# A change to a kernel

A Trainium2 kernel in raw Bass. Each change is traced through the code before it is run; then its result is given, and at the end why.

## The inputs

From the reference program:

~~~python
kernel_name = 'mk_perceiver_d2_seqx_r8_67aae6'
~~~

The reference program's inputs, by name, type and shape:

~~~text
x: float32 [1, 64, 128]
ctx_1024: float32 [1, 6272, 128]
mask_SxS2_ik0: int32 [64, 6272]
L0_xattn_W_q: float32 [128, 1024]
L0_xattn_W_k: float32 [128, 1024]
L0_xattn_W_v: float32 [128, 1024]
L0_xattn_W_o: float32 [1024, 128]
L0_attn_qkv: float32 [384, 128]
L0_attn_wo: float32 [128, 128]
L0_ffn_router_w: float32 [8, 128]
L0_ffn_gate_w: float32 [8, 512, 128]
L0_ffn_up_w: float32 [8, 512, 128]
L0_ffn_down_w: float32 [8, 128, 512]
L1_xattn_Wq: float32 [128, 1024]
L1_xattn_Wk: float32 [128, 1024]
L1_xattn_Wv: float32 [128, 1024]
L1_xattn_Wo: float32 [1024, 128]
L1_xattn_bo: float32 [128]
L1_attn_Wq: float32 [128, 128]
L1_attn_Wk: float32 [128, 128]
L1_attn_Wv: float32 [128, 128]
L1_attn_Wb: float32 [128, 4]
L1_attn_conv_w_q: float32 [128, 4]
L1_attn_conv_w_k: float32 [128, 4]
L1_attn_conv_w_v: float32 [128, 4]
L1_attn_fir_short_w: float32 [4, 32, 5]
L1_attn_fir_long_w: float32 [4, 32, 64]
L1_attn_mlp_w1: float32 [144, 128]
L1_attn_mlp_b1: float32 [128]
L1_attn_mlp_w2: float32 [128, 4]
L1_attn_mlp_b2: float32 [4]
L1_attn_logit_temp: float32 [1]
L1_attn_conv_res_logit: float32 [4]
L1_attn_rms_w: float32 [32]
L1_attn_Wo: float32 [128, 128]
L1_ffn_W_in: float32 [128, 512]
L1_ffn_b_in: float32 [512]
L1_ffn_W_out: float32 [512, 128]
L1_ffn_b_out: float32 [128]
~~~

## The kernel

This version passes the check below. Parts that the changes do not touch are left out, as marked.

~~~python
from contextlib import ExitStack
from functools import partial
import numpy as np
import concourse.bass as bass
from concourse import mybir
P = 128
S = 64
D = 128
H = 16
DK = 64
PAIRS = H // 2
NK = 6272
KT = NK // P
CH = 7
# ... lines 15 to 20 stand in the diff
FT = FF // P
PIECE = EXPERTS * FF // 2
AH, AD = 16, 8
DH, DD = 4, 32
FIR_S, FIR_L, TAPS = 5, 64, 4
# ... lines 26 to 28 left out
G_READY, G_COPIED = {0: 1, 1: 3, 2: 6}, {0: 1, 1: 4, 2: 7}
# ... lines 30 to 34 left out
MASKED = -1e20
# ... lines 36 to 43 left out
STEPS = CH * RT
BUFS, HALF_BUFS = 4, 5
PV_LAG, ADD_LAG = 5, 6
POOL_FROM = 4
TURN_BANKS, PV_BANKS = (4, 5), (6, 7)
# ... lines 49 to 51 left out
AX = mybir.AxisListType.X
F32 = mybir.dt.float32
BF16 = mybir.dt.bfloat16
F16 = mybir.dt.float16
# ... lines 56 to 58 left out
CONST = {}
_at = 0
for _name, _width in [("ident", P), ("ones", P), ("block32", P), ("later", S), ("upto", S), ("head8", DH),
                      ("half", 2), ("pairs", P), ("cos", AD), ("sin", AD), ("head32", DH), ("iota8", EXPERTS),
                      ("tiny", 1), ("w1scale", 1)]:
    CONST[_name] = (_at, _at + _width)
    _at += _width
CONST_W = _at
# ... lines 67 to 72 left out
PARAM_W = _at
def constants():
    t = np.zeros((P, CONST_W), np.float32)
    def put(name, value):
        a, b = CONST[name]
# ... lines 78 to 81 left out
    put("ones", 1.0)
# ... lines 83 to 97 left out
def level_masks():
    t = np.zeros((P, LEVELS, S), np.float32)
    u, at = np.arange(P)[:, None] % S, np.arange(S)[None]
    for level in range(LEVELS):
        t[:, level, :] = ((u >> level) + 1 == (at >> level)) * ((at >> level) % 2 == 1)
    return t
def build(nc, dram):
    with ExitStack() as ctx:
        def sb(name, shape, dt=F32):
            return ctx.enter_context(nc.sbuf_tensor(name, shape, dt))
        sems = {}
        def sem(name):
            if name not in sems:
                sems[name] = ctx.enter_context(nc.semaphore(name))
            return sems[name]
        ps = ctx.enter_context(nc.psum_tensor("ps", [P, 8, 512], F32))
        cst = sb("cst", [P, CONST_W])
        par = sb("par", [P, PARAM_W])
        x = sb("x", [P, D])
        ctxN = sb("ctxN", [P, KT * D])
        ctxT_parts = sb("ctxT_parts", [P, 2 * NK], F16)
# ... lines 119 to 125 stand in the diff
        descale = sb("descale", [P, 2])
        ch_scale = sb("ch_scale", [P, 1])
        ch_back = sb("ch_back", [P, 1])
        u_back = sb("u_back", [P, 1])
        shifted = sb("shifted", [P, CH * RT])
        wq = sb("wq", [P, H * DK])
        wkT = sb("wkT", [P, PAIRS, D])
        w_qT = wq[:].rearrange("p (j d) -> p j d", j=PAIRS)
        w_qk = (w_qT, wkT)
# ... lines 135 to 140 left out
        ctxT_raw = moe[:, 0:NK]
# ... lines 142 to 145 left out
        def C(name, rows=slice(0, P)):
            return cst[rows, CONST[name][0]:CONST[name][1]]
        def W(name, rows=slice(0, P)):
            return par[rows, PARAM[name][0]:PARAM[name][1]]
# ... lines 150 to 163 left out
        GT_parts = sb("GT_parts", [P, 2, RT * P], F16)
        probs = sb("probs", [P, 4, CK])
        scrap = probs[:, 2:4, :].rearrange("p b k -> p (b k)")
        probsT = sb("probsT", [P, BUFS, CK])
        halves = sb("halves", [P, HALF_BUFS, 2, CK], F16)
        probsT_parts = probsT[:].rearrange("p b k -> p (b k)").bitcast(F16).rearrange("p (b h k) -> p b h k", b=4, h=2)
        negmax = sb("negmax", [P, (CH + 1) * RT])
        alpha = sb("alpha", [P, CH * RT])
        chunksum = sb("chunksum", [P, CH * RT])
        den = sb("den", [P, RT])
        rden = sb("rden", [P, RT])
        U = sb("U", [P, RT, D])
        GT = U
        UT = sb("UT", [P, RT, P])
        def mask_raw(c):
            if c < MASK_SLOTS:
                return moe[:, NK + c * CK:NK + (c + 1) * CK].bitcast(I32)
            return UT[:].rearrange("p r c -> p (r c)")[:, 0:CK].bitcast(I32)
        OT = sb("OT", [P, PAIRS, 2, S])
        QT = OT[:, 0:4, :, :].rearrange("p j a s -> p (j a) s")
# ... lines 184 to 228 left out
        X = late(P, 2, DD + S)
# ... lines 230 to 265 left out
        D_GIVEN = {"qk": 1, "v": 2, "norm": 3, "short": 4, "a": 5, "gram": 6, "vb": 7, "b": 8, "u": 9, "o": 10, "long": 11,
                   "sturned": 12, "hidden": 13, "gate": 14, "mturned": 15, "y": 16}
# ... lines 268 to 274 stand in the diff
                eng.wait_ge(sem("ld_" + name), 16 * DMAS[name])
        WEIGHTS_AT = {24: ("in1", w_qT, "wqT1"), 27: ("in1", wkT[:], "wkT1"), 30: ("out0", wv[:], "wv0"),
                      33: ("out0", wo[:], "wo0"), 36: ("ffn", win[:], "win"), 38: ("ffn", wout[:], "wout"),
                      40: ("small_attn", a_w[:], "a_w"), 42: ("delta", d_w[:], "d_w"), 44: ("delta", w1s[:], "w1s")}
# ... lines 279 to 298 left out
        def turned(L, n, ago=0):
            k = dma_index(L, n) - ago
            return sem(f"turned{k % HALF_BUFS}"), 16 * (k // HALF_BUFS + 1)
        @block.sync
        def _(sp):
# ... lines 304 to 310 stand in the diff
                part = slice(i * PIECE, (i + 1) * PIECE)
                for name, at in (("gateT", 0), ("upT", 1), ("downT", 2)):
                    sp.dma_start(moe[:, (2 * at + i) * PIECE:(2 * at + i + 1) * PIECE],
                                 dram[name][:, part]).then_inc(sem("ld_experts"), 16)
            def turn_ctx(c):
                part = slice(2 * c * CK, 2 * (c + 1) * CK)
                sp.wait_ge(sem("ctxT_ready"), c + 1)
                sp.dma_start_transpose(ctxN_parts[:, part].rearrange("p (t d) -> p t d", d=P),
                                       ctxT_parts[:, part]).then_inc(sem(f"ctxN{c % 2}"), 16)
            def turn(L, n):
                if on_pe(L, n):
                    return
                sp.wait_ge(*lower_of(L, n))
                if n >= BUFS:
                    sp.wait_ge(sem("pv_done"), L * STEPS + n - BUFS + 1)
                sp.dma_start_transpose(probsT_parts[:, n % BUFS, :, :].rearrange("p h (k r) -> p (h k) r", r=P),
                                       halves_of(L, n).rearrange("p h k -> p (h k)")).then_inc(turned(L, n)[0], 16)
            for c in range(CH):
                keys = slice(c * CK, (c + 1) * CK)
                sp.dma_start(ctxT_raw[:, keys], dram["ctxT"][:, keys]).then_inc(sem(f"ld_ctxT{c}"), 16)
            for c in range(4):
                load_mask(c)
            turn_ctx(0)
# ... lines 334 to 339 stand in the diff
                    turn_ctx(n // RT + 1)
                if n in WEIGHTS_AT:
                    name, t, src = WEIGHTS_AT[n]
                    load(name, t, src)
            sp.wait_ge(sem("ctxT_ready"), CH)
            sp.wait_ge(sem("mask_ready"), CH)
            load_experts(0)
            load_experts(1)
            sp.wait_ge(sem("y_ready"), 1)
            load("out1", wv[:], "wv1")
            load("out1", wo[:], "wo1")
            for n in range(STEPS):
                turn(1, n)
            load("conv", conv_w.rearrange("p i k d -> p (i k d)"), "conv")
            load("conv", levels.rearrange("p l t -> p (l t)"), "levels")
            load("fir", fir_short.rearrange("p k d -> p (k d)"), "fir_short")
            load("fir", fir_long.rearrange("p k h d -> p (k h d)"), "fir_long")
            sp.wait_ge(sem("result"), 1)
            sp.dma_start(dram["out"], out_s).then_inc(sem("stored"), 16)
            sp.wait_ge(sem("stored"), 16)
        def flash_pe(pe, L):
            base = L * STEPS
            def score(n):
                c, r, b = n // RT, n % RT, n % 2
                if n >= 2:
                    pe.wait_ge(sem("negmax_ready"), base + n - 1)
                if n == RT // 2:
# ... lines 367 to 373 stand in the diff
                                        ctxT_parts[:, keys:keys + width], start=(g_part == 0 and c_part == 0),
                                        stop=(g_part == 1))
                ins.then_inc(sem("scores_ready"), 1)
            def turn(n):
# ... lines 378 to 381 left out
                for t in range(TC):
                    ins = pe.transpose(ps[:, turn_banks(n)[t // 4], t % 4 * P:(t % 4 + 1) * P],
                                       probs[:, n % BUFS, t * P:(t + 1) * P], ident)
# ... lines 385 to 387 left out
            def pv(n):
                c, b, bank = n // RT, n % BUFS, PV_BANKS[n % len(PV_BANKS)]
# ... lines 390 to 398 left out
                for p_part, c_part in ((0, 0), (0, 1), (1, 0)):
                    for k in range(TC):
                        at = 2 * c * CK + c_part * CK + k * D
                        ins = pe.matmul(ps[:, bank, 0:D], probsT_parts[:, b, p_part, k * P:(k + 1) * P],
                                        ctxN_parts[:, at:at + D], start=(p_part == 0 and c_part == 0 and k == 0),
                                        stop=(p_part == 1 and k == TC - 1))
# ... lines 405 to 416 stand in the diff
                if 1 <= i < STEPS - 2 and on_pe(L, i - 1):
# ... lines 418 to 422 left out
                else:
                    stay_warm(pe, 7, 2)
# ... lines 425 to 428 left out
        def flash_act(act, L):
            base = L * STEPS
            def exps(n):
                if n >= RT:
                    act.wait_ge(sem("negmax_ready"), base + n + 1)
                    act.activation(alpha[:, n:n + 1], negmax[:, n:n + 1], ACT.Exp,
                                   bias=negmax[:, n + RT:n + RT + 1], scale=-1.0)
                act.wait_ge(sem("shifted"), base + n + 1)
                act.activation(probs[:, n % BUFS, :], probs[:, n % BUFS, :], ACT.Exp, bias=shifted[:, n:n + 1],
                               scale=-1.0, accum_out=chunksum[:, n:n + 1]).then_inc(sem("exp_done"), 1)
            def upper(n):
# ... lines 440 to 442 left out
                act.copy(halves_of(L, n)[:, 0, :], probs[:, n % BUFS, :]).then_inc(sem("upper_done"), 1)
            def turned_upper(n):
# ... lines 445 to 450 left out
                act.copy(probsT_parts[:, n % BUFS, 0, 4 * P:CK],
                         ps[:, turn_banks(n)[1], 0:CK - 4 * P]).then_inc(sem("p_upper"), 1)
            for i in range(STEPS + 2):
# ... lines 454 to 459 stand in the diff
                if i >= 2 and on_pe(L, i - 2):
                    turned_upper(i - 2)
        def lower(eng, L, n):
            eng.wait_ge(sem("upper_done"), dma_index(L, n) + 1)
            eng.tensor_tensor(halves_of(L, n)[:, 1, :], probs[:, n % BUFS, :], halves_of(L, n)[:, 0, :],
                              ALU.subtract).then_inc(lower_of(L, n)[0], 1)
        def flash_dve(dve, L, aside={}):
            base = L * STEPS
            def maximum(n):
                b = n % 2
                dve.wait_ge(sem("scores_ready"), base + n + 1)
                if L == 0 and n % RT == 0:
                    dve.wait_ge(sem("mask_ready"), n // RT + 1)
# ... lines 473 to 479 left out
                if L == 0:
                    added = maskb[:, n // RT * CK:(n // RT + 1) * CK]
                else:
                    added = zero[:].broadcast_to([P, CK])
                scored = ps[:, 2 * b:2 * b + 2, :].rearrange("p h k -> p (h k)")[:, 0:CK]
                dve.tensor_tensor_reduce(out=probs[:, n % BUFS, :], in0=scored, in1=added,
                                         scale=descale[:, L:L + 1], scalar=negmax[:, n:n + 1], op0=ALU.add,
                                         op1=ALU.min, accum_out=negmax[:, n + RT:n + RT + 1]).then_inc(
# ... lines 488 to 491 left out
            def add(n):
# ... lines 493 to 501 left out
                dve.scalar_tensor_tensor(U[:, r, :], U[:, r, :], alpha[:, n:n + 1],
                                         ps[:, PV_BANKS[n % len(PV_BANKS)], 0:D], ALU.mult, ALU.add).then_inc(
                    sem("u_added"), 1)
            def invert(r):
                dve.wait_ge(sem("den_added"), base + (CH - 1) * RT + r + 1)
                dve.reciprocal(rden[:, r:r + 1], den[:, r:r + 1]).then_inc(sem("den_inverted"), 1)
            def turned_lower(n):
                for part, (a, w) in enumerate(((0, 4 * P), (4 * P, CK - 4 * P))):
                    dve.wait_ge(sem("p_upper"), 2 * pe_index(L, n) + part + 1)
                    dve.tensor_tensor(probsT_parts[:, n % BUFS, 1, a:a + w], ps[:, turn_banks(n)[part], 0:w],
                                      probsT_parts[:, n % BUFS, 0, a:a + w], ALU.subtract).then_inc(sem("p_lower"), 1)
            for i in range(STEPS + ADD_LAG):
# ... lines 514 to 521 left out
                if i >= ADD_LAG:
                    add(i - ADD_LAG)
                    if i - ADD_LAG >= (CH - 1) * RT:
                        invert((i - ADD_LAG) % RT)
# ... lines 526 to 538 stand in the diff
            seq(dve.reciprocal(ch_scale[:], whole))
            dve.wait_ge(sem("ch_back"), 1)
            dve.tensor_tensor(squares[:, 2:3], ch_back[:], ch_back[:], ALU.mult).then_inc(sem("squares"), 1)
            dve.tensor_scalar(ch_scale[:], ch_scale[:], CTX_SCALE, None, ALU.mult).then_inc(sem("ch_scale"), 1)
            dve.tensor_scalar(u_back[:], whole, 1.0 / CTX_SCALE, None, ALU.mult).then_inc(sem("ch_back"), 1)
# ... lines 544 to 551 stand in the diff
            b = bound[:, L, :]
            seq(dve.tensor_copy(b[:, 0:3], total))
# ... lines 554 to 559 left out
        def scale_g_dve(dve, seq, L):
# ... lines 561 to 563 left out
            dve.tensor_scalar(g_scale[:, L:L + 1], b[:, 4:5], ch_back[:], HALF_SCALE, ALU.mult,
                              ALU.mult).then_inc(sem("g_scale"), 1)
            dve.wait_ge(sem("g_scale"), L + 1)
            return b[:, 4:5]
        def descale_dve(dve, seq, L, kappa):
            seq(dve.reciprocal(descale[:, L:L + 1], kappa))
            seq(dve.tensor_scalar(descale[:, L:L + 1], descale[:, L:L + 1], -(DK ** -0.5), None, ALU.mult))
# ... lines 571 to 591 left out
            pool.wait_ge(sem("ln_var"), i + 1)
            pool.tensor_tensor(rstd[rows], veps[rows], pows[rows, 0:1], ALU.pow).then_inc(sem("ln_rstd"), 1)
# ... lines 594 to 599 stand in the diff
            pe.wait_ge(sem("ln_xn"), i + 1)
            if i < 4:
# ... lines 602 to 604 left out
            if i < 5:
                stay_warm(pe, 2, 2 if i else 1)
        def fold_q_pe(pe, i, src):
            if i == 0:
                for j in range(PAIRS):
# ... lines 610 to 617 stand in the diff
                            rows, half = slice(par_ * DK, (par_ + 1) * DK), par_ ^ swap
                            j, col = 4 * half + k, k * P + par_ * S
                            ins = pe.matmul(ps[:, 4 + half, col:col + S], wkT[rows, j, :], QT[rows, j, :],
                                            start=True, stop=True)
                            if swap == 0 and k == PAIRS // 2 - 1:
                                ins.then_inc(sem("q_ready"), 1)
# ... lines 624 to 630 stand in the diff
                return
            for half in range(2):
                fold_half_pe(pe, i, src, half)
        def fold_half_pe(pe, i, src, half):
            for k in range(PAIRS // 2):
                bank = 6 if i == 1 and half == k == 0 else 4 + half
                for par_ in range(2):
                    for side in range(2):
                        rows, col = slice(side * S, (side + 1) * S), k * P + par_ * S
                        ins = pe.matmul(ps[rows, bank, col:col + S], w_qk[par_][:, 4 * half + k, rows], src[:, 0:S],
                                        start=True, stop=True)
                if bank == 6:
                    ins.then_inc(sem("g_ready"), 1)
            ins.then_inc(sem("g_ready"), 1)
        def fold_weights_pe(pe):
            for j in range(PAIRS):
                for par_ in range(2):
                    rows = slice(par_ * DK, (par_ + 1) * DK)
                    ins = pe.matmul(ps[:, QK_BANKS[par_][j // 4], j % 4 * D:(j % 4 + 1) * D], w_qT[rows, j, :],
                                    wkT[rows, j, :], start=True, stop=True)
            ins.then_inc(sem("w_folded"), 1)
        def fold_weights_act(act):
            act.wait_ge(sem("w_folded"), 1)
            for par_ in range(2):
                for half in range(2):
                    act.copy(w_qk[par_][:, 4 * half:4 * half + 4, :].rearrange("p j d -> p (j d)"),
# ... lines 657 to 667 stand in the diff
                ctxT_first_dve(dve, 0)
# ... lines 669 to 701 stand in the diff
                act.wait_ge(sem("q_ready"), 1)
                act.copy(QT[:, 4:8, :].rearrange("p j s -> p (j s)"), ps[:, 1, 0:4 * S]).then_inc(
                    sem("q_copied"), 1)
# ... lines 705 to 723 stand in the diff
            for j in range(PAIRS):
                if i == 2:
# ... lines 726 to 779 left out
        def turn_u_pe(pe, L, tiles):
            for r in tiles:
                pe.wait_ge(sem("u_scaled"), L * RT + r + 1)
                bank = 0 if r == RT - 1 else 4 + r // 4
                col = 0 if r == RT - 1 else r % 4 * P
                ins = pe.transpose(ps[:, bank, col:col + P], U[:, r, :], ident)
# ... lines 786 to 791 left out
        def turn_u_act(act, L):
            def scale(r):
                act.wait_ge(sem("den_inverted"), L * RT + r + 1)
                act.wait_ge(sem("u_added"), L * STEPS + (CH - 1) * RT + r + 1)
                act.activation(U[:, r, :], U[:, r, :], ACT.Copy, scale=rden[:, r:r + 1]).then_inc(sem("u_scaled"), 1)
            def copy(half, a, b):
                act.wait_ge(sem("u_turned"), 3 * L + half + 1)
                act.activation(UT[:, a:b, :].rearrange("p r c -> p (r c)"), ps[:, 4 + half, 0:(b - a) * P], ACT.Copy,
                               scale=u_back[:]).then_inc(sem("ut_copied"), 1)
            for r in range(RT - 2):
                scale(r)
            act.wait_ge(sem("ch_back"), 2)
            copy(0, 0, 4)
            scale(RT - 2)
            scale(RT - 1)
            copy(1, 4, RT - 1)
# ... lines 808 to 821 stand in the diff
            project_pe(pe, 0, 0)
            loaded(pe, "in1")
# ... lines 824 to 826 left out
            loaded(pe, "small_attn")
# ... lines 828 to 830 left out
            stay_warm(pe, 6, 6)
# ... lines 832 to 834 left out
            stay_warm(pe, 6, 6)
# ... lines 836 to 843 left out
            stay_warm(pe, 6, 22)
# ... lines 845 to 865 left out
            loaded(pe, "par", "experts")
            pe.matmul(ps[:, 0, 0:EXPERTS], xnT[:], W("router"), start=True, stop=True).then_inc(sem("m_logits"), 1)
            def gate_up(e):
                if e >= 4:
                    pe.wait_ge(sem("m_h"), e - 3)
                for i, w in enumerate((gateT, upT)):
                    for f in range(FT):
                        for side in range(2):
                            at = (e * FT + f) * P + side * S
                            col = (i * FT + f) * S
                            ins = pe.matmul(ps[side * S:(side + 1) * S, GATE_BANKS[e % 4], col:col + S],
                                            w[:, at:at + S], xnT[:, 0:S], start=True, stop=True)
# ... lines 878 to 887 left out
            pe.matmul(ps[:, 1, 2 * D:2 * D + 3], C("ones"), squares[:, 2:5], start=True, stop=True)
# ... lines 889 to 891 left out
            pe.matmul(ps[:, 1, 0:2 * EXPERTS], C("ones", slice(0, S)), rt16[0:S, :], start=True,
# ... lines 893 to 899 left out
            stay_warm(pe, 4, 4)
# ... lines 901 to 906 left out
            loaded(pe, "out1")
            project_pe(pe, 1, 1)
            stay_warm(pe, 6, 3)
            pe.wait_ge(sem("o1_ready"), 1)
            pe.matmul(ps[:, 7, 0:S], o1, C("pairs")[:, 0:S], start=True, stop=True).then_inc(sem("o1_turned"), 1)
            stay_warm(pe, 6, 2)
            pe.wait_ge(sem("o1T_ready"), 1)
            fold_q_pe(pe, 2, o1T)
            stay_warm(pe, 6, 1)
# ... lines 916 to 922 stand in the diff
                        ins = pe.matmul(ps[rows, 3 - half, k * S:(k + 1) * S], GT[:, half * RT // 2 + k, rows], o1T,
# ... lines 924 to 929 left out
            stay_warm(pe, 6, 8)
# ... lines 931 to 948 left out
            def conv(i, bank, col):
                for k in range(TAPS):
                    for side in range(2):
                        rows = slice(side * S, (side + 1) * S)
                        ins = pe.matmul(ps[rows, bank, col:col + S], conv_w[:, i, k, rows], xpad[:, k + 1:k + 1 + S],
                                        start=(k == 0), stop=(k == TAPS - 1))
                return ins
            def conv_twice(i, bank):
                for side in range(2):
                    channels = slice(side * S, (side + 1) * S)
                    for k in range(TAPS):
                        for later in range(2):
                            at = side ^ later
                            ins = pe.matmul(ps[at * S:(at + 1) * S, bank, side * (S + 1):(side + 1) * (S + 1)],
# ... lines 963 to 965 left out
            def fir(first, last):
                for k in range(first, last):
# ... lines 968 to 972 left out
            def by_head(bank, left, right):
# ... lines 974 to 1007 left out
            for k in range(FIR_S):
                for side in range(2):
                    rows = slice(side * S, (side + 1) * S)
                    at = FIR_L - FIR_S + k
# ... lines 1012 to 1059 left out
            pe.matmul(ps[:, 5, 0:8], C("ones", slice(0, 1)), W("b2", slice(0, 1)).unsqueeze(1).broadcast_to([1, 2, 4]),
# ... lines 1061 to 1067 left out
            stay_warm(pe, 0, 14)
# ... lines 1069 to 1078 left out
            for i, rows in enumerate((tokens, slice(0, P))):
# ... lines 1080 to 1087 left out
                stay_warm(pe, 2, 5) if i == 0 else stay_warm(pe, 1, 7)
# ... lines 1089 to 1103 left out
        def _(pool):
# ... lines 1105 to 1110 left out
            pool.memset(alpha[:, 0:RT], 0.0)
            pool.memset(den[:], 0.0).then_inc(sem("cleared"), 1)
# ... lines 1113 to 1119 stand in the diff
            pool.wait_ge(sem("cleared"), 3)
            norm_pool(pool, 0)
            def mask(c):
                pool.wait_ge(sem(f"ld_mask{c}"), 16)
                pool.tensor_scalar(maskb[:, c * CK:(c + 1) * CK], mask_raw(c), 0.0, MASKED, ALU.is_equal,
                                   ALU.mult).then_inc(sem("mask_ready"), 1)
            def ctxT_upper(c):
                raw = ctxT_raw[:, c * CK:(c + 1) * CK]
                pseq(pool.tensor_tensor(raw, raw, ch_scale[:].broadcast_to([P, CK]), ALU.mult))
                pseq(pool.tensor_copy(ctxT_parts[:, 2 * c * CK:(2 * c + 1) * CK], raw))
            def ctxT_lower(c):
                pool.tensor_tensor(ctxT_parts[:, (2 * c + 1) * CK:(2 * c + 2) * CK], ctxT_raw[:, c * CK:(c + 1) * CK],
# ... lines 1132 to 1142 stand in the diff
                if not on_pe(0, n) and not on_vector(0, n):
                    lower(pool, 0, n)
                if n == 2:
                    mask(1)
                c, part = 2 + (n - POOL_FROM) // 6, (n - POOL_FROM) % 6
                if n >= POOL_FROM and c < CH:
                    if part == 0:
                        ctxT_upper(c)
                    if part == 2:
                        ctxT_lower(c)
                    if part == 4:
# ... lines 1154 to 1166 left out
            for i in range(1, 5):
                if i == 2:
# ... lines 1169 to 1171 left out
                    pool.memset(U[:], 0.0).then_inc(sem("cleared"), 1)
# ... lines 1173 to 1175 left out
                if i == 3:
                    pool.wait_ge(sem("m_down"), EXPERTS // 2)
                    for n in range(STEPS):
                        if not on_pe(1, n) and not on_vector(1, n):
                            lower(pool, 1, n)
# ... lines 1181 to 1186 stand in the diff
                    loaded(pool, "delta", "conv")
                    pool.wait_ge(sem("o1T_ready"), 1)
# ... lines 1189 to 1194 left out
        def _(act):
            steps = [0]
            def seq(ins):
                steps[0] += 1
# ... lines 1199 to 1205 stand in the diff
            turn_u_act(act, 0)
            project_act(act, 0)
            fold_weights_act(act)
            act.wait_ge(sem("w_qk_ready"), 4)
            seq(act.activation(scrap[:, 0:PAIRS * D], wq[:], ACT.Square, accum_out=squares[:, 3:4]))
            act.activation(scrap[:, 0:PAIRS * D], wkT[:].rearrange("p j d -> p (j d)"), ACT.Square,
                           accum_out=squares[:, 4:5]).then_inc(sem("squares"), 1)
# ... lines 1213 to 1222 left out
            loaded(act, "par")
            seq(act.activation(tmpp[:, 0:1], W("temp"), ACT.Abs))
            seq(act.activation(tmpp[:, 1:2], tmpp[:, 0:1], ACT.Exp, scale=-1.0))
# ... lines 1226 to 1233 left out
            act.activation(sres[:, 1, :], W("res"), ACT.Exp, scale=-1.0).then_inc(sem("d_early"), 1)
            loaded(act, "delta")
            act.activation(w1s[:], w1s[:], ACT.Copy, scale=C("w1scale", slice(0, 16))).then_inc(sem("d_early"), 1)
# ... lines 1237 to 1262 left out
            act.activation(tb, ps[:, 1, 3 * S:4 * S], ACT.Tanh, scale=0.5).then_inc(sem("d_act"), 1)
# ... lines 1264 to 1286 left out
            act.activation(gsm, gsm, ACT.Exp, scale=rtemp[:]).then_inc(sem("d_gexp"), 1)
            for f in range(FT):
                act.wait_ge(sem("f_hidden"), f + 1)
                ins = act.activation(hid[:, f, :], ps[:, 3 + f, 0:S], ACT.Gelu,
                                     bias=par[:, PARAM["b_in"][0] + f:PARAM["b_in"][0] + f + 1])
            ins.then_inc(sem("f_gelu"), 1)
        @block.vector
        def _(dve):
            steps = [0]
            def seq(ins):
                steps[0] += 1
                ins.then_inc(sem("dve_step"), 1)
# ... lines 1299 to 1305 stand in the diff
            turn_u_dve(dve, 0)
# ... lines 1307 to 1312 stand in the diff
            r1, r2 = rot1.rearrange("p (h d) -> p h d", d=AD), rot2.rearrange("p (h d) -> p h d", d=AD)
            hd = AD // 2
# ... lines 1315 to 1330 left out
            def normalise(exp_name, name):
                dve.wait_ge(sem(exp_name), 1)
                seq(dve.tensor_reduce(ssum[:], sm, AX, ALU.add))
# ... lines 1334 to 1336 left out
            for half in range(2):
# ... lines 1338 to 1340 left out
                seq(dve.scalar_tensor_tensor(sm[:, rs, :], sc, 0.0, C("later").unsqueeze(1).broadcast_to([P, 4, S]),
                                             ALU.is_equal, ALU.max))
                seq(dve.scalar_tensor_tensor(sm2[:, rs, :], sm[:, rs, :], NEVER, sc, ALU.mult, ALU.add))
                dve.tensor_reduce(smx[:, rs], sm2[:, rs, :], AX, ALU.max, negate=True).then_inc(sem("a_max"), 1)
            for half in range(2):
                rs = slice(4 * half, 4 * half + 4)
                dve.wait_ge(sem("a_exp"), half + 1)
                seq(dve.tensor_reduce(ssum[:, rs], sm[:, rs, :], AX, ALU.add))
# ... lines 1349 to 1357 left out
            dve.tensor_reduce(nlog[:], ps[:, 0, 0:EXPERTS], AX, ALU.max, negate=True).then_inc(sem("m_nlog"), 1)
# ... lines 1359 to 1362 left out
            for k in range(2):
                dve.tensor_scalar(chosen[:, k, :], C("iota8"), topf[:, k:k + 1], None, ALU.is_equal)
# ... lines 1365 to 1393 left out
            seq(dve.tensor_scalar(pair_coef[:, 0, :], sides[:, 0, :], C("half")[:, 0:1], None, ALU.mult))
            seq(dve.scalar_tensor_tensor(pair_coef[:, 1, :], sides[:, 1, :], C("half")[:, 1:2], pair_coef[:, 0, :],
                                         ALU.mult, ALU.add))
# ... lines 1397 to 1500 left out
            def square_sums(b, i):
                dve.wait_ge(sem("d_squares"), i)
                dve.tensor_reduce(stat(b, 3), heads_of(sqs, b), AX, ALU.add).then_inc(sem("d_l2"), 1)
# ... lines 1504 to 1526 left out
            for b, name, bank in ((2, "o", 2), (3, "long", 7)):
                dve.wait_ge(sem("d_given"), D_GIVEN[name])
                dve.tensor_copy(br[:, b, :], ps[:, bank, 0:S]).then_inc(sem("d_brcopied"), 1)
# ... lines 1530 to 1560 left out
            dve.tensor_reduce(oms[:], osq, AX, ALU.add).then_inc(sem("d_msq"), 1)
# ... lines 1562 to 1587 left out
def kernel(**inputs):
# ... lines 1589 to 1593 left out
    par = {
# ... lines 1595 to 1600 left out
    def tiles(w):
# ... lines 1602 to 1643 left out
    dram, feed = {}, {}
    for name, v in arrays.items():
        v = np.ascontiguousarray(v)
        feed[f"in_{name}"] = v
        dram[name] = nc.dram_tensor(f"in_{name}", v.shape, mybir.dt.from_np(v.dtype), kind="ExternalInput").ap()
    dram["out"] = nc.dram_tensor("out", (D, S), F32, kind="ExternalOutput").ap()
# ... lines 1650 to 1652 left out
~~~

## The check

Each version is built for the chip and then run in the instruction-level simulator with its race detector on. The run must end, and the outputs must be finite and agree with the reference within bounds. A version can fail by a data race, a semaphore race, a deadlock, NaN or inf, wrong values, a read of memory that it has not written, or a refusal by the build. The simulator fills memory that was never written with NaN and refuses most reads of bytes that still belong to an earlier tile. The race detector takes semaphore waits and drains, with what follows from them, as order. Queue order serves between TensorE's matmuls and transposes, except in the row-tile case below; on another engine it does not order a compute instruction's write after an earlier compute instruction's read, whatever the distance. It also counts as data races, when nothing orders them, two engines on one PSUM bank and 32-partition quadrant, reads included; two matmuls from different row tiles of one tiling mode into one bank and quadrant; and two Pool instructions in which different Q7 cores both read or both write the same 16 partitions, the cores being counted from each operand's start partition. A wait on an engine's compute instruction covers its earlier compute instructions. Most reads of SBUF or PSUM bytes last written under another tensor's name are refused, padding included.

## Change 1, to the kernel above

~~~diff
--- before.py
+++ after.py
@@ -15,6 +15,8 @@
 TC = KT // CH
 CK = TC * P
 HALF = CK // 2
+FIRST_KEYS = (slice(0, 4 * P), slice(4 * P, CK))
+MASK_PART = 320
 RT = H * S // P
 EXPERTS = 8
 FF = 512
@@ -119,7 +121,7 @@
         maskb = sb("maskb", [P, NK], BF16)
         ctxN_parts = ctxN[:].bitcast(F16)
         zero = sb("zero", [P, 1], BF16)
-        ch_amax = sb("ch_amax", [P, CH + 2])
+        ch_amax = sb("ch_amax", [P, CH + 3])
         squares = sb("squares", [P, 5])
         bound = sb("bound", [P, 2, 5])
         g_scale = sb("g_scale", [P, 2])
@@ -268,7 +270,7 @@
         D_ACT = {"qk": 1, "v": 2, "tanh": 3, "root": 4}
         D_DVE = {"sq": 1, "kbeta": 2, "kscaled": 3, "r": 4, "qhat": 5, "bm": 6}
         D_EARLY = {"res": 1, "w1": 2}
-        DMAS = {"x": 1, "cst": 1, "par": 1, "in0": 2, "out0": 2, "in1": 2, "out1": 2, "small_attn": 1, "experts": 6,
+        DMAS = {"x": 1, "cst": 1, "par": 2, "in0": 1, "wkT0": 1, "out0": 2, "in1": 2, "out1": 2, "small_attn": 1, "experts": 6,
                 "delta": 2, "ffn": 2, "conv": 2, "fir": 2}
         def loaded(eng, *names):
             for name in names:
@@ -304,7 +306,8 @@
             def load(name, dst, src):
                 sp.dma_start(dst, dram[src]).then_inc(sem("ld_" + name), 16)
             load("x", x[:], "x")
-            load("cst", cst[:], "cst")
+            first = CONST["ones"][1]
+            sp.dma_start(cst[:, 0:first], dram["cst"][:, 0:first]).then_inc(sem("ld_cst"), 16)
             def load_mask(c):
                 sp.dma_start(mask_raw(c), dram["mask"][:, c * CK:(c + 1) * CK]).then_inc(sem(f"ld_mask{c}"), 16)
             def load_experts(i):
@@ -334,6 +337,7 @@
             for c in range(4, CH):
                 load_mask(c)
             load("par", par[:], "par")
+            sp.dma_start(cst[:, first:], dram["cst"][:, first:]).then_inc(sem("ld_par"), 16)
             for n in range(STEPS):
                 turn(0, n)
                 if n % RT == 3 and n // RT + 1 < CH:
@@ -367,7 +371,23 @@
                     pe.wait_ge(sem("g_copied"), G_COPIED[L + 1] - 1)
                 if r == 0 and L == 0:
                     pe.wait_ge(sem("ctxT_ready"), c + 1)
-                for h, (at, width) in enumerate(((0, 4 * P), (4 * P, CK - 4 * P))):
+                halves_at = tuple(enumerate(((0, 4 * P), (4 * P, CK - 4 * P))))
+                if n == 0:
+                    pe.wait_ge(sem("g_first"), L + 1)
+                    for g_part, c_part in ((0, 0), (0, 1), (1, 0)):
+                        if L == 0 and (g_part, c_part) == (0, 1):
+                            pe.wait_ge(sem("ctxT_ready"), 1)
+                        if g_part:
+                            pe.wait_ge(sem("g_copied"), G_COPIED[L])
+                        for h, (at, width) in halves_at:
+                            if L == 0 and g_part == c_part == 0:
+                                pe.wait_ge(sem("ctxT_upper"), h + 1)
+                            keys = c_part * CK + at
+                            ins = pe.matmul(ps[:, h, 0:width], GT_parts[:, g_part, 0:P], ctxT_parts[:, keys:keys + width],
+                                            start=(g_part == 0 and c_part == 0), stop=(g_part == 1))
+                    ins.then_inc(sem("scores_ready"), 1)
+                    return
+                for h, (at, width) in halves_at:
                     for g_part, c_part in ((0, 0), (0, 1), (1, 0)):
                         keys = 2 * c * CK + c_part * CK + at
                         ins = pe.matmul(ps[:, 2 * b + h, 0:width], GT_parts[:, g_part, r * P:(r + 1) * P],
@@ -405,12 +425,11 @@
                 ins.then_inc(sem("pv_done"), 1)
             if L == 1:
                 fold_half_pe(pe, 1, xnT, 0)
-            pe.wait_ge(sem("g_copied"), G_COPIED[L])
             score(0)
+            pe.wait_ge(sem("g_copied"), G_COPIED[L] + 1)
+            score(1)
             if L == 1:
                 fold_half_pe(pe, 1, xnT, 1)
-            pe.wait_ge(sem("g_copied"), G_COPIED[L] + 1)
-            score(1)
             for i in range(STEPS + PV_LAG):
                 if i + 2 < STEPS:
                     score(i + 2)
@@ -454,6 +473,7 @@
                 if i < STEPS:
                     exps(i)
                 if i == 0:
+                    g_upper_act(act, L)
                     upper(0)
                 if 2 <= i <= STEPS and not on_pe(L, i - 1):
                     upper(i - 1)
@@ -526,13 +546,14 @@
         def channel_max_dve(dve, chunks):
             for c in chunks:
                 dve.wait_ge(sem(f"ld_ctxT{c}"), 16)
-                dve.tensor_reduce(ch_amax[:, c:c + 1], ctxT_raw[:, c * CK:(c + 1) * CK], AX, ALU.max,
+                width = HALF if c == CH - 1 else CK
+                dve.tensor_reduce(ch_amax[:, c:c + 1], ctxT_raw[:, c * CK:c * CK + width], AX, ALU.max,
                                   apply_absolute_value=True).then_inc(sem("ch_max"), 1)
         def channel_scales_dve(dve, seq):
-            whole = ch_amax[:, CH + 1:CH + 2]
-            dve.wait_ge(sem("ch_max"), CH)
+            whole = ch_amax[:, CH + 2:CH + 3]
+            dve.wait_ge(sem("ch_max"), CH + 1)
             dve.wait_ge(sem("zeroed"), 1)
-            seq(dve.tensor_reduce(whole, ch_amax[:, 0:CH + 1], AX, ALU.max))
+            seq(dve.tensor_reduce(whole, ch_amax[:, 0:CH + 2], AX, ALU.max))
             seq(dve.tensor_scalar(whole.bitcast(I32), whole.bitcast(I32), EVEN_EXPONENT, None, ALU.bitwise_and))
             dve.tensor_scalar(ch_back[:], whole, 1.0 / (CTX_SCALE * HALF_SCALE), None,
                               ALU.mult).then_inc(sem("ch_back"), 1)
@@ -544,8 +565,8 @@
             dve.wait_ge(sem("ch_scale"), 1)
         def ctxT_first_dve(dve, half):
             dve.wait_ge(sem("ctxT_upper"), half + 1)
-            keys = slice(half * HALF, (half + 1) * HALF)
-            dve.scalar_tensor_tensor(ctxT_parts[:, CK + half * HALF:CK + (half + 1) * HALF], ctxT_raw[:, keys],
+            keys = FIRST_KEYS[half]
+            dve.scalar_tensor_tensor(ctxT_parts[:, CK + keys.start:CK + keys.stop], ctxT_raw[:, keys],
                                      ch_scale[:], ctxT_parts[:, keys], ALU.mult,
                                      ALU.subtract).then_inc(sem("ctxT_ready" if half else "ctxT_lower"), 1)
         def bound_dve(dve, seq, L, total):
@@ -594,6 +615,10 @@
         def stay_warm(pe, bank, k):
             for _ in range(k):
                 pe.matmul(ps[:, bank, 0:P], ident, ident, start=True, stop=True)
+        def keep_busy(pe, k):
+            for _ in range(k):
+                pe.matmul(ps[:, 6, :], U[:, 0, :].bitcast(F16)[:, 0:P],
+                          U[:].rearrange("p r d -> p (r d)").bitcast(F16)[:, 0:4 * P], start=True, stop=True)
         def norm_pe(pe, i):
             if i:
                 stay_warm(pe, 2, WARM[i])
@@ -610,8 +635,9 @@
                     ins = pe.matmul(ps[:, j // 4, j % 4 * S:(j % 4 + 1) * S], wq[:, j * P:(j + 1) * P], src[:, 0:S],
                                     start=True, stop=True)
                 ins.then_inc(sem("q_ready"), 1)
-                stay_warm(pe, 6, 2)
+                keep_busy(pe, 2)
                 pe.wait_ge(sem("q_copied"), 2)
+                loaded(pe, "wkT0")
                 for swap in range(2):
                     for k in range(PAIRS // 2):
                         for par_ in range(2):
@@ -624,7 +650,7 @@
                     if swap == 0:
                         pe.wait_ge(sem("q_ready"), 3)
                 ins.then_inc(sem("g_ready"), 2)
-                stay_warm(pe, 6, 7)
+                keep_busy(pe, 6)
                 pe.wait_ge(sem("squares"), 2)
                 pe.matmul(ps[:, 7, 2 * D:2 * D + 3], C("ones"), squares[:, 0:3], start=True,
                           stop=True).then_inc(sem("bound_summed"), 1)
@@ -657,11 +683,11 @@
                              ps[:, QK_BANKS[par_][half], :]).then_inc(sem("w_qk_ready"), 1)
         def fold_q_dve(dve, seq, i):
             if i == 0:
-                channel_max_dve(dve, (0, 2))
+                channel_max_dve(dve, (0,))
                 dve.wait_ge(sem("q_ready"), 1)
                 dve.tensor_copy(QT[:, 0:4, :].rearrange("p j s -> p (j s)"), ps[:, 0, 0:4 * S]).then_inc(
                     sem("q_copied"), 1)
-                channel_max_dve(dve, (3, 6))
+                channel_max_dve(dve, (2, 3, 4, 6))
                 channel_scales_dve(dve, seq)
                 dve.wait_ge(sem("bound_summed"), 1)
                 bound_dve(dve, seq, 0, ps[:, 7, 2 * D:2 * D + 3])
@@ -669,33 +695,34 @@
                 ctxT_first_dve(dve, 1)
             if i < 2:
                 kappa = scale_g_dve(dve, seq, i)
-                for tiles in (slice(0, P), slice(P, 4 * P)):
-                    first = tiles.start == 0
-                    bank = 6 if i == 1 and first else 4
-                    dve.wait_ge(sem("g_ready"), G_READY[i] + (i == 1 and not first))
-                    seq(dve.tensor_scalar(GT_parts[:, 0, tiles], ps[:, bank, tiles], g_scale[:, i:i + 1], None,
-                                          ALU.mult))
-                    g_lower_dve(dve, i, tiles, bank)
-                    if first:
-                        descale_dve(dve, seq, i, kappa)
+                tile, bank = slice(0, P), 6 if i == 1 else 4
+                dve.wait_ge(sem("g_ready"), G_READY[i])
+                dve.tensor_scalar(GT_parts[:, 0, tile], ps[:, bank, tile], g_scale[:, i:i + 1], None,
+                                  ALU.mult).then_inc(sem("g_first"), 1)
+                dve.wait_ge(sem("g_first"), i + 1)
+                g_lower_dve(dve, i, tile, bank)
+                descale_dve(dve, seq, i, kappa)
+                g_lower_dve(dve, i, slice(P, 4 * P), 4)
                 return
             dve.wait_ge(sem("g_ready"), G_READY[i])
             dve.tensor_scalar(GT[:, 0:4, :].rearrange("p r c -> p (r c)"), ps[:, 4, :], DK ** -0.5, None,
                               ALU.mult).then_inc(sem("g_copied"), 1)
         def g_lower_dve(dve, i, cols, bank):
-            if bank == 5:
-                dve.wait_ge(sem("g_upper"), i + 1)
+            if cols.start:
+                dve.wait_ge(sem("g_upper"), 2 * i + (2 if bank == 5 else 1))
             at = cols.start % (4 * P)
             dve.scalar_tensor_tensor(GT_parts[:, 1, cols], ps[:, bank, at:at + cols.stop - cols.start],
                                      g_scale[:, i:i + 1], GT_parts[:, 0, cols], ALU.mult,
                                      ALU.subtract).then_inc(sem("g_copied"), 1)
         def channel_sum_act(act, c):
             act.wait_ge(sem(f"ld_ctxT{c}"), 16)
-            act.activation({1: probs[:, 0, :], 4: probs[:, 1, :], 5: probsT[:, 0, :]}[c], ctxT_raw[:, c * CK:(c + 1) * CK], ACT.Abs,
-                           accum_out=ch_amax[:, c:c + 1]).then_inc(sem("ch_max"), 1)
+            last = c == CH - 1
+            keys = slice(c * CK + HALF if last else c * CK, (c + 1) * CK)
+            act.activation({1: probs[:, 0, :], 5: probsT[:, 0, :], 6: probs[:, 1, 0:HALF]}[c], ctxT_raw[:, keys], ACT.Abs,
+                           accum_out=ch_amax[:, c + last:c + last + 1]).then_inc(sem("ch_max"), 1)
         def fold_q_act(act, i):
             if i == 0:
-                loaded(act, "in0")
+                loaded(act, "wkT0")
                 act.activation(scrap[:, 0:PAIRS * D], wkT[:].rearrange("p j d -> p (j d)"), ACT.Square,
                                accum_out=squares[:, 0:1])
                 channel_sum_act(act, 1)
@@ -705,19 +732,24 @@
                 act.wait_ge(sem("q_copied"), 2)
                 act.activation(scrap[:, PAIRS * D:PAIRS * D + PAIRS * S], QT.rearrange("p j s -> p (j s)"), ACT.Square,
                                accum_out=squares[:, 1:2]).then_inc(sem("squares"), 1)
-                channel_sum_act(act, 4)
                 channel_sum_act(act, 5)
+                channel_sum_act(act, 6)
                 act.wait_ge(sem("ch_scale"), 1)
-                for half in range(2):
-                    keys = slice(half * HALF, (half + 1) * HALF)
+                for keys in FIRST_KEYS:
                     act.activation(ctxT_parts[:, keys], ctxT_raw[:, keys], ACT.Copy,
                                    scale=ch_scale[:]).then_inc(sem("ctxT_upper"), 1)
-            act.wait_ge(sem("g_ready"), G_READY[i] + (2 if i == 1 else 1))
             if i == 2:
+                act.wait_ge(sem("g_ready"), G_READY[i] + 1)
                 act.activation(GT[:, 4:8, :].rearrange("p r c -> p (r c)"), ps[:, 5, :], ACT.Copy,
                                scale=DK ** -0.5).then_inc(sem("g_upper"), 1)
                 return
+            act.wait_ge(sem("g_ready"), G_READY[i] + 1)
             act.wait_ge(sem("g_scale"), i + 1)
+            act.activation(GT_parts[:, 0, P:4 * P], ps[:, 4, P:4 * P], ACT.Copy,
+                           scale=g_scale[:, i:i + 1]).then_inc(sem("g_upper"), 1)
+        def g_upper_act(act, i):
+            if i == 1:
+                act.wait_ge(sem("g_ready"), G_READY[i] + 2)
             act.activation(GT_parts[:, 0, 4 * P:8 * P], ps[:, 5, :], ACT.Copy,
                            scale=g_scale[:, i:i + 1]).then_inc(sem("g_upper"), 1)
         def project_pe(pe, L, i):
@@ -808,14 +840,13 @@
         @block.tensor
         def _(pe):
             pe.wait_ge(sem("cleared"), 2)
-            for _ in range(11):
-                pe.matmul(ps[:, 6, :], U[:, 0, :].bitcast(F16)[:, 0:P],
-                          U[:].rearrange("p r d -> p (r d)").bitcast(F16)[:, 0:4 * P], start=True, stop=True)
-            loaded(pe, "cst", "in0")
+            keep_busy(pe, 10)
+            loaded(pe, "cst")
             norm_pe(pe, 0)
+            loaded(pe, "in0")
             pe.wait_ge(sem("ln_xnT"), 1)
             fold_q_pe(pe, 0, xnT)
-            stay_warm(pe, 6, 8)
+            keep_busy(pe, 5)
             flash_pe(pe, 0)
             turn_u_pe(pe, 0, range(4, RT - 1))
             loaded(pe, "out0")
@@ -916,7 +947,7 @@
             pe.wait_ge(sem("g_copied"), G_COPIED[2])
             for half in range(2):
                 if half:
-                    pe.wait_ge(sem("g_upper"), 3)
+                    pe.wait_ge(sem("g_upper"), 5)
                 for k in range(RT // 2):
                     for side in range(2):
                         rows = slice(side * S, (side + 1) * S)
@@ -1113,7 +1144,7 @@
             pool.memset(U[:], 0.0).then_inc(sem("cleared"), 1)
             pool.memset(pows[:], -0.5)
             pool.memset(negmax[:, 0:RT], 3e38).then_inc(sem("cleared"), 1)
-            pool.memset(ch_amax[:, CH:CH + 1], 1e-20)
+            pool.memset(ch_amax[:, CH + 1:CH + 2], 1e-20)
             pool.memset(zero[:], 0.0).then_inc(sem("zeroed"), 1)
             pool.memset(xpad[:], 0.0).then_inc(sem("pads"), 1)
             pool.memset(vpad[:], 0.0).then_inc(sem("pads"), 1)
@@ -1132,11 +1163,13 @@
                                    ctxT_parts[:, 2 * c * CK:(2 * c + 1) * CK], ALU.subtract).then_inc(
                     sem("ctxT_ready"), 1)
             pool.wait_ge(sem("ld_mask0"), 16)
-            pool.tensor_scalar(maskb[:, 0:HALF], mask_raw(0)[:, 0:HALF], 0.0, MASKED, ALU.is_equal, ALU.mult)
+            part = slice(0, MASK_PART)
+            pool.tensor_scalar(maskb[:, part], mask_raw(0)[:, part], 0.0, MASKED, ALU.is_equal, ALU.mult)
             bound_pool(pool, 0)
-            pool.wait_ge(sem("ctxT_ready"), 1)
-            pool.tensor_scalar(maskb[:, HALF:CK], mask_raw(0)[:, HALF:CK], 0.0, MASKED, ALU.is_equal,
+            part = slice(MASK_PART, CK)
+            pool.tensor_scalar(maskb[:, part], mask_raw(0)[:, part], 0.0, MASKED, ALU.is_equal,
                                ALU.mult).then_inc(sem("mask_ready"), 1)
+            pool.wait_ge(sem("ch_scale"), 1)
             ctxT_upper(1)
             ctxT_lower(1)
             for n in range(STEPS):
@@ -1181,6 +1214,7 @@
                         if 12 <= n < 28 and n % 2 == 0:
                             quantise_weights((n - 12) // 8, (n - 12) // 2 % 4)
                         if n == 30:
+                            loaded(pool, "par")
                             pool.tensor_copy(LT.rearrange("p l a t -> p (l a) t"),
                                              C("pairs")[:, 0:S].unsqueeze(1).broadcast_to([P, 2 * LEVELS, S])).then_inc(
                                 sem("d_lt_ident"), 1)
@@ -1199,7 +1233,7 @@
                 ins.then_inc(sem("act_step"), 1)
                 act.wait_ge(sem("act_step"), steps[0])
             act.dma_start(wq[:], dram["wq0"]).then_inc(sem("ld_in0"), 16)
-            act.dma_start(wkT[:], dram["wkT0"]).then_inc(sem("ld_in0"), 16)
+            act.dma_start(wkT[:], dram["wkT0"]).then_inc(sem("ld_wkT0"), 16)
             fold_q_act(act, 0)
             act.wait_ge(sem("cleared"), 3)
             flash_act(act, 0)
@@ -1299,7 +1333,6 @@
                 dve.wait_ge(sem("dve_step"), steps[0])
             loaded(dve, "x")
             norm_dve(dve, seq, 0)
-            loaded(dve, "cst")
             fold_q_dve(dve, seq, 0)
             dve.wait_ge(sem("cleared"), 3)
             flash_dve(dve, 0, {1: partial(g_lower_dve, dve, 0, slice(4 * P, 8 * P), 5)})
@@ -1307,6 +1340,7 @@
             project_dve(dve, 0)
             dve.wait_ge(sem("y_ready"), 1)
             seq(dve.tensor_tensor(x[:], x[:], ps[:, 3, 0:D], ALU.add))
+            loaded(dve, "par")
             norm_dve(dve, seq, 1)
             dve.wait_ge(sem("a_given"), A_GIVEN["qkv"])
             heads = ps[:, 0, 0:2 * D].rearrange("p (h d) -> p h d", d=AD)
~~~

### Trace

1. The diff, in order.
- Constants: `FIRST_KEYS` = keys 0:512 and 512:896, `MASK_PART` = 320.
- `ch_amax` grows from 9 to 10 columns.
- `DMAS`: `par` 2, `in0` 1, new `wkT0` 1.
- sync: `cst` is split at column 256, the tail counted on `ld_par`.
- `score`: a separate path for n == 0, with `g_first`, `ctxT_upper` and `g_copied` waits.
- `flash_pe`: fold and score order. `flash_act`: `g_upper_act` after `exps(0)`.
- Channel maxima: chunk 6 split between Vector and Scalar, chunk 4 moved to Vector.
- `ctxT_first_dve` uses the 512/384 split.
- `keep_busy` (bank 6, reads `U`) replaces some `stay_warm`; `wkT0` wait added.
- `fold_q_dve`, `g_lower_dve`, `fold_q_act`: the upper part of G tiles 1 to 3 (bank 4, columns P:4P) moves to Scalar; `g_upper` counts change.
- PE start, and `g_upper` 5.
- Pool: memset column 8, mask split at 320, `ctxT_ready` wait replaced by `ch_scale`.
- `loaded` for `par` added on Pool and Vector, `cst` dropped on Vector.

2. `ch_amax`. Vector writes columns 0, 2, 3, 4, 6. Scalar writes 1, 5 and, for c = 6, `c + last` = 7. Pool memsets column 8; `whole` is column 9 and reduces 0:9. `ch_max` gets 5 + 3 = 8 = `CH + 1`. Vector reads keys 5376:5824 of chunk 6 and Scalar 5824:6272, so the chunk is complete. Scalar's throwaway output in `probs[:, 1, 0:HALF]` is 448 wide, as its input is, and the `ch_max` wait puts it before Vector's `maximum(1)`. This closes.

3. Loads. `ld_cst` gets 16 for `ident` and `ones`. `ld_par` gets 32 from two DMAs, and `loaded` waits for 32, the full total. `wq` has `ld_in0` 16, and PE waits for it before the Q matmuls. `wkT` has `ld_wkT0` 16, and both PE (before the swap loop) and Scalar wait for it. Pool's `C("pairs")` has its new wait. Some users of later `cst` columns on PE stand in omitted lines; Vector waits for `par` before `norm_dve(dve, seq, 1)`, which would cover users fed by it. Nothing printed breaks here.

4. `keep_busy`. It reads `U`, zeroed before the second `cleared`, for which PE waits at its start. The first later writer of `U` is Vector's `add(0)`, whose operand is PE's `pv(0)` result. That PE instruction comes after both `keep_busy` calls; the wait in `add` is omitted. Bank 6 is written only by PE in this phase: for i = 0 G lies in banks 4 and 5, and the bound in bank 7. All the filler matmuls have K = 128. No fault is visible.

5. G counts. For L = 0 `g_first` is 1; `g_copied` is 1 after tile 0, 2 after tiles 1 to 3, 3 after the aside. `g_upper` is 1 after P:4P and 2 after 4P:8P, matching `2 * i + (2 if bank == 5 else 1)`. For L = 1 they are 3 and 4, and the GT copy of i = 2 gives 5, which PE awaits.
Can L = 1 lock? PE does fold half 0 (`g_ready` 4), then `score(0)`, then waits for `g_copied` 5. Vector needs `g_upper` 3, and Scalar needs `g_ready` 4 and `g_scale` 2 for it. None of these needs half 1. `g_upper_act` waits for `g_ready` 5, which PE gives after `score(1)`, while `exps(0)` needs only score 0. No cycle.

6. Who touches bank 4 for L = 0? PE finishes with `ins.then_inc(sem("g_ready"), 2)`, so `g_ready` is at 2.
Vector: `tile, bank = slice(0, P), 6 if i == 1 else 4` gives bank 4. After `scale_g_dve`, which increments `g_scale` to 1, it waits for `g_ready` 1, reads `ps[:, 4, 0:128]` in the `tensor_scalar`, and reads it again in `g_lower_dve(dve, i, tile, bank)`.
Scalar: `act.wait_ge(sem("g_ready"), G_READY[i] + 1)` is 2, then `act.wait_ge(sem("g_scale"), i + 1)` is 1, then it reads `ps[:, 4, P:4 * P]`.
Does anything order the two? The `g_scale` increment precedes both Vector reads, so Scalar's wait covers neither. Vector's `g_lower_dve` with `cols.start` 0 skips the `g_upper` wait, so neither first-tile read follows Scalar's read. Scalar does not wait for `g_first` or `g_copied`. Both engines are therefore free to read all four quadrants of bank 4 together.
The columns differ, but the Trainium skill (PSUM, bank collisions) says that Scalar and Vector reads of one bank and quadrant collide even at disjoint columns, and the check counts reads. In the old code Vector alone read bank 4 here, and Scalar's read was of bank 5. For L = 1 the first tile lies in bank 6 and the later Vector read of bank 4 waits for `g_upper` 3, so the conflict belongs to L = 0.

7. `score(0)`. Banks 0 and 1 take widths 512 and 384, with `start` only on (0, 0) and `stop` on the last. Keys are `c_part * CK + at`, equal to the general form at c = 0. The earlier `if r == 0 and L == 0` wait for `ctxT_ready` 1 still stands in front, so the finer waits save nothing and harm nothing. `g_first` also follows both `ctxT_first_dve` calls in Vector's order.

8. Pool's changed wait. Formerly `ctxT_ready` 1 held Pool before `ctxT_lower(1)`, which itself increments `ctxT_ready`. Now Pool waits for `ch_scale` 1 only. Vector's increment comes from `ctxT_first_dve(dve, 1)`, after `bound_dve` and after Scalar's second `ctxT_upper`. `bound_pool` can follow `bound_dve`, but its lines are omitted, and `bound_dve` comes before `ctxT_first_dve` in any case. On the printed lines Pool's increment is not ordered after Vector's, so `sp.wait_ge(sem("ctxT_ready"), c + 1)` with c = 0 can be met by either one. The transpose could then read the lower part of chunk 0 before it is written. This is a second fault, a semaphore race.

9. Mask parts 0:320 and 320:896 cover the chunk, and `mask_ready` rides on the second. Both operations are on Pool with equal partitions, so each core stays on its own 16. This closes.

10. Weighing. The bank 4 overlap has no ordering on any schedule, and both engines are released by the same `g_scale` increment, so their reads fall together. Pool's chunk 1 increment comes after a mask part and three passes over 896 elements, so it probably lands after Vector's, and its race is likely met later. The forecast is a data race on PSUM bank 4 between Scalar and Vector; the `ctxT_ready` semaphore race is the main alternative.

Verdict before the run: it fails with a data race (chance of passing: 4 in 100).

### Result

The version failed with a data race.

~~~text
PsumBankConflict: PSUM bank conflict (core 0): DVE READ(ps) and the earlier Activation READ(ps) both use PSUM bank 4, partitions 0-31, and nothing orders them: the earlier instruction is Activation instruction #11 and engine DVE is only synchronized with Activation instructions through #10.
Prior Instruction I-5105 : ACT Activation wait:S[g_scale]>=1 out=[dt.float16@GT_parts_set+128:[[2048, 128], [1, 384]]] in=[dt.float32@ps_set+2176:[[4096, 128], [1, 384]], 0, dt.float32@g_scale_set:[[2, 128], [1, 1]], 0] func=ActivationFunctionType.Copy  update:S[g_upper]++1
Current Instruction I-6135 : DVE TensorScalarPtr wait:S[g_ready]>=1 out=[dt.float16@GT_parts_set:[[2048, 128], [1, 128]]] in=[dt.float32@ps_set+2048:[[4096, 128], [1, 128]], dt.float32@g_scale_set:[[2, 128], [1, 1]]] op0=AluOpType.mult reverse0=False op1=AluOpType.bypass reverse1=False apply_transpose=False is_tensor_scalar_addr=False is_scalar_tensor_tensor=False is_tensor_tensor_scan=False negate_second_output=False  update:S[g_first]++1
~~~

## Trying a fix

Step 6 found this: Activation I-5105 and DVE I-6135 read bank 4 unordered. Scalar must follow Vector's second first-tile read, so it waits for `g_copied`, not `g_first`. Step 8's `ctxT_ready` race is mended by a wait before `ctxT_lower(1)`, leaving `ctxT_upper(1)` early.

~~~diff
--- before.py
+++ after.py
@@ -746,4 +746,5 @@
             act.wait_ge(sem("g_ready"), G_READY[i] + 1)
             act.wait_ge(sem("g_scale"), i + 1)
+            act.wait_ge(sem("g_copied"), G_COPIED[i])
             act.activation(GT_parts[:, 0, P:4 * P], ps[:, 4, P:4 * P], ACT.Copy,
                            scale=g_scale[:, i:i + 1]).then_inc(sem("g_upper"), 1)
@@ -1172,4 +1173,5 @@
             pool.wait_ge(sem("ch_scale"), 1)
             ctxT_upper(1)
+            pool.wait_ge(sem("ctxT_ready"), 1)
             ctxT_lower(1)
             for n in range(STEPS):
~~~

`g_copied` reaches 1 and 4 from Vector's first-tile `g_lower_dve`, before Vector waits for the new `g_upper` counts, so neither layer gains a cycle and bank 4 changes hands in order. Pool's increment now follows Vector's, which needs only Scalar's `ctxT_upper` and the bound. No count changes. The remaining risk is a fault in the many omitted lines, such as a PSUM reuse or a constant read before its load. Chance of passing: 83 in 100.

The patched version passed the check.

The pass bears out both waits together; neither hunk ran alone, and the patched version was not run on a chip. The patch cures the overlap but over-orders i = 1, where Vector's first tile lies in bank 6; a guard for i = 0 would do. Scalar's early bank 4 read and Pool's early `ctxT_lower(1)` are given up. The try's "needs only Scalar's `ctxT_upper` and the bound" leaves out Vector's own waits for `ch_max` 8 and `zeroed` 1; Scalar's `ctxT_upper` needs both through `ch_scale`, so they add no cycle. Its "Scalar must follow" is too strict: for i = 0 Vector's first-tile reads could instead wait for Scalar's `g_upper` 1, since either order of the reads keeps them apart.

## Why change 1 failed

The deciding rule is bank times quadrant, reads included; it stands in the check's text and on the Trainium skill's PSUM page. A wait on a shared scale orders only what precedes its increment. Before the change, Vector alone read bank 4; Scalar read bank 5, and Vector's later read of bank 5 waited for `g_upper`, so on Scalar's side the `g_scale` wait was enough.

On a chip the same overlap would be harmful: the PSUM page measured Scalar and Vector reads of one bank and quadrant raising `PSUM_COLLISION` and mostly returning wrong data, at disjoint columns too.

The trace in hindsight. The forecast was right, and step 6 decided it. The result confirms that pair.

Step 4 miscounts when it says "both `keep_busy` calls": the diff has four, with 10, 2, 6 and 5 matmuls. All four come before `pv(0)`, so its conclusion stands, and for i = 0 bank 6 did hold nothing else.

Step 8's doubt, that Pool's `ctxT_lower(1)` could meet the sync engine's `ctxT_ready` wait, was not tested by the failing run. The patched version puts `pool.wait_ge(sem("ctxT_ready"), 1)` before that call, so Pool's increment follows the one that the wait counts. Its pass does not show whether the race would have been reported. Steps 3, 4 and 8 leaned partly on left-out lines, and said so.

To carry over. When part of a PSUM bank's evacuation moves to a second engine, check that waits order each of its accesses to that bank and quadrant either before or after each of the first engine's. A wait for a shared scale does not do this when the first engine's accesses come after the scale's increment.
